# First-round hand-over of the count and weight sums in PSUM between the Activation and Vector engines in the adjacency-building stage

A Trainium2 kernel in raw Bass, reviewed for correctness before it was run.

## The reference

~~~python
import numpy as np
import jax
import jax.numpy as jnp
def _softmax(x, axis=-1):
    return jax.nn.softmax(x, axis=axis)
def _gelu(x):
    return jax.nn.gelu(x, approximate=True)
def _silu(x):
    return jax.nn.silu(x)
def _sigmoid(x):
    return jax.nn.sigmoid(x)
def _layernorm(x, axis=-1, eps=1e-05):
    m = jnp.mean(x, axis=axis, keepdims=True)
    v = jnp.var(x, axis=axis, keepdims=True)
    return (x - m) / jnp.sqrt(v + eps)
def _scatter_add(tgt, idx, src, axis=0):
    return tgt.at[idx].add(src)
def _segment_sum(src, seg, n):
    return jax.ops.segment_sum(src, seg, n)
kernel_name = 'mk_gnn_preln_d4_gnn_r8_d6638f'
def setup_inputs(seed: int=0):
    np.random.seed(seed)
    _w = jnp.asarray
    def _rec_inputs():
        import jax
        import jax.numpy as jnp
        _gk = jax.random.key(seed)
        x = 7.22e-05 + 1 * jax.random.normal(jax.random.fold_in(_gk, 1), (2048, 512), jnp.float32)
        _s = jax.random.randint(jax.random.fold_in(_gk, 2), (32768,), 0, 2048, jnp.int32)
        _d = jax.random.randint(jax.random.fold_in(_gk, 3), (32768,), 0, 2048, jnp.int32)
        _loop = jnp.arange(2048, dtype=jnp.int32)
        src = jnp.concatenate([_s, _d, _loop])
        dst = jnp.concatenate([_d, _s, _loop])
        _o = jnp.argsort(dst, stable=True)
        src = src[_o]
        dst = dst[_o]
        edge_attr_16 = -0.000585658 + 0.999949 * jax.random.normal(jax.random.fold_in(_gk, 12), (67584, 16), jnp.float32)
        edge_weight = jax.random.uniform(jax.random.fold_in(_gk, 14), (67584,), jnp.float32, 0.0, 0.999996)
        return (x, src, dst, edge_attr_16, edge_weight)
    x, src, dst, edge_attr_16, edge_weight = _rec_inputs()
    def _L0_gnn_setup():
        import jax, jax.numpy as jnp
        import numpy as np
        B = 32
        N = 512
        HID = 512
        H = 8
        E = 32768
        ED = 16
        key = jax.random.key(seed)
        ks = jax.random.split(key, 12)
        x = jax.random.normal(ks[0], (B * N, HID), jnp.float32)
        batch = jnp.repeat(jnp.arange(B, dtype=jnp.int64), N)
        g = jax.random.randint(ks[1], (E,), 0, B)
        src = g * N + jax.random.randint(ks[2], (E,), 0, N)
        dst = g * N + jax.random.randint(ks[3], (E,), 0, N)
        edge_index = jnp.stack([src, dst]).astype(jnp.int64)
        edge_attr = jax.random.normal(ks[4], (E, ED), jnp.float32)
        s = 1.0 / np.sqrt(HID).astype(np.float32)
        Wq = jax.random.normal(ks[5], (HID, HID), jnp.float32) * s
        Wk = jax.random.normal(ks[6], (HID, HID), jnp.float32) * s
        Wv = jax.random.normal(ks[7], (HID, HID), jnp.float32) * s
        Wo = jax.random.normal(ks[8], (HID, HID), jnp.float32) * s
        We = jax.random.normal(ks[9], (ED, H), jnp.float32) * (1.0 / np.sqrt(ED).astype(np.float32))
        bq = jnp.zeros((HID,), jnp.float32)
        bk = jnp.zeros((HID,), jnp.float32)
        bv = jnp.zeros((HID,), jnp.float32)
        bo = jnp.zeros((HID,), jnp.float32)
        be = jnp.zeros((H,), jnp.float32)
        return dict(x=x, batch=batch, edge_index=edge_index, edge_attr=edge_attr, Wq=Wq, bq=bq, Wk=Wk, bk=bk, Wv=Wv, bv=bv, Wo=Wo, bo=bo, We=We, be=be, num_graphs=B)
    _L0_gnn_all = _L0_gnn_setup()
    _L0_gnn_in = {k: v for k, v in _L0_gnn_all.items() if k in ('Wq', 'bq', 'Wk', 'bk', 'Wv', 'bv', 'Wo', 'bo', 'We', 'be')}
    del _L0_gnn_all
    def _L1_gnn_setup():
        import jax, jax.numpy as jnp
        import numpy as np
        N = 1250
        E = 20000
        IN = 512
        HID = 512
        OUT = 512
        def _gcn_norm(edge_index, n):
            loops = jnp.arange(n, dtype=edge_index.dtype)
            row = jnp.concatenate([edge_index[0], loops])
            col = jnp.concatenate([edge_index[1], loops])
            deg = jax.ops.segment_sum(jnp.ones_like(col, jnp.float32), col, num_segments=n)
            dis = jnp.where(deg > 0, jax.lax.rsqrt(jnp.maximum(deg, 1.0)), 0.0)
            norm = dis[row] * dis[col]
            return (row, col, norm)
        def _gcn_layer(x, row, col, norm, W, b, n):
            h = x @ W
            msg = h[row] * norm[:, None]
            out = jax.ops.segment_sum(msg, col, num_segments=n)
            return out + b
        key = jax.random.key(seed)
        ks = jax.random.split(key, 8)
        x = jax.random.normal(ks[0], (N, IN), dtype=jnp.float32)
        edge_index = jax.random.randint(ks[1], (2, E), 0, N, dtype=jnp.int64)
        def w(k, fi, fo):
            return jax.random.normal(k, (fi, fo), dtype=jnp.float32) * (1.0 / np.sqrt(fi)).astype(np.float32)
        return {'x': x, 'edge_index': edge_index, 'W1': w(ks[2], IN, HID), 'b1': jnp.zeros((HID,), jnp.float32), 'W2': w(ks[3], HID, HID), 'b2': jnp.zeros((HID,), jnp.float32), 'W3': w(ks[4], HID, OUT), 'b3': jnp.zeros((OUT,), jnp.float32)}
    _L1_gnn_all = _L1_gnn_setup()
    _L1_gnn_in = {k: v for k, v in _L1_gnn_all.items() if k in ('W1', 'b1', 'W2', 'b2', 'W3', 'b3')}
    del _L1_gnn_all
    def _L2_gnn_setup():
        import jax, jax.numpy as jnp
        import numpy as np
        N_NODES = 6250
        N_EDGES = 50000
        IN_DIM = 512
        OUT_DIM = 512
        key = jax.random.key(seed)
        k1, k2, k3, k4 = jax.random.split(key, 4)
        x = jax.random.normal(k1, (N_NODES, IN_DIM), dtype=jnp.float32)
        edge_index = jax.random.randint(k2, (2, N_EDGES), 0, N_NODES, dtype=jnp.int64)
        W = jax.random.normal(k3, (OUT_DIM, IN_DIM), dtype=jnp.float32) / np.sqrt(IN_DIM)
        b = jax.random.normal(k4, (OUT_DIM,), dtype=jnp.float32) * 0.01
        return {'x': x, 'edge_index': edge_index, 'W': W, 'b': b}
    _L2_gnn_all = _L2_gnn_setup()
    _L2_gnn_in = {k: v for k, v in _L2_gnn_all.items() if k in ('W', 'b')}
    del _L2_gnn_all
    def _L3_gnn_setup():
        import jax, jax.numpy as jnp
        import numpy as np
        N_NODES = 6250
        D_IN = 512
        D_OUT = 512
        N_EDGES = 50000
        key = jax.random.key(seed)
        k1, k2, k3, k4 = jax.random.split(key, 4)
        features = jax.random.normal(k1, (N_NODES, D_IN), dtype=jnp.float32)
        limit = float(np.sqrt(6.0 / (D_IN + D_OUT)))
        weight = jax.random.uniform(k2, (D_IN, D_OUT), dtype=jnp.float32, minval=-limit, maxval=limit)
        edge_index = jax.random.randint(k3, (2, N_EDGES), 0, N_NODES, dtype=jnp.int64)
        edge_vals = jax.random.uniform(k4, (N_EDGES,), dtype=jnp.float32)
        return {'features': features, 'weight': weight, 'edge_vals': edge_vals, 'edge_index': edge_index}
    _L3_gnn_all = _L3_gnn_setup()
    _L3_gnn_in = {k: v for k, v in _L3_gnn_all.items() if k in ('weight',)}
    del _L3_gnn_all
    return {'x': x, 'src': src, 'dst': dst, 'edge_attr_16': edge_attr_16, 'edge_weight': edge_weight, 'L0_gnn_Wq': _L0_gnn_in['Wq'], 'L0_gnn_bq': _L0_gnn_in['bq'], 'L0_gnn_Wk': _L0_gnn_in['Wk'], 'L0_gnn_bk': _L0_gnn_in['bk'], 'L0_gnn_Wv': _L0_gnn_in['Wv'], 'L0_gnn_bv': _L0_gnn_in['bv'], 'L0_gnn_Wo': _L0_gnn_in['Wo'], 'L0_gnn_bo': _L0_gnn_in['bo'], 'L0_gnn_We': _L0_gnn_in['We'], 'L0_gnn_be': _L0_gnn_in['be'], 'L1_gnn_W1': _L1_gnn_in['W1'], 'L1_gnn_b1': _L1_gnn_in['b1'], 'L1_gnn_W2': _L1_gnn_in['W2'], 'L1_gnn_b2': _L1_gnn_in['b2'], 'L1_gnn_W3': _L1_gnn_in['W3'], 'L1_gnn_b3': _L1_gnn_in['b3'], 'L2_gnn_W': _L2_gnn_in['W'], 'L2_gnn_b': _L2_gnn_in['b'], 'L3_gnn_weight': _L3_gnn_in['weight']}
def reference(x, src, dst, edge_attr_16, edge_weight, L0_gnn_Wq, L0_gnn_bq, L0_gnn_Wk, L0_gnn_bk, L0_gnn_Wv, L0_gnn_bv, L0_gnn_Wo, L0_gnn_bo, L0_gnn_We, L0_gnn_be, L1_gnn_W1, L1_gnn_b1, L1_gnn_W2, L1_gnn_b2, L1_gnn_W3, L1_gnn_b3, L2_gnn_W, L2_gnn_b, L3_gnn_weight):
    import jax
    import jax.numpy as jnp
    def _L0_gnn_ref(x, batch, edge_index, edge_attr, Wq, bq, Wk, bk, Wv, bv, Wo, bo, We, be, num_graphs):
        import jax, jax.numpy as jnp
        import numpy as np
        B = 32
        N = 512
        HID = 512
        H = 8
        E = 32768
        ED = 16
        n_total, hid = x.shape
        n = n_total // num_graphs
        hd = hid // H
        scale = 1.0 / jnp.sqrt(jnp.asarray(hd, x.dtype))
        q = (x @ Wq + bq).reshape(num_graphs, n, H, hd)
        k = (x @ Wk + bk).reshape(num_graphs, n, H, hd)
        v = (x @ Wv + bv).reshape(num_graphs, n, H, hd)
        attn = jnp.einsum('bnhd,bmhd->bnmh', q, k) * scale
        eb = edge_attr @ We + be
        b_idx = edge_index[0] // n
        loc_src = edge_index[0] % n
        loc_dst = edge_index[1] % n
        attn = attn.at[b_idx, loc_src, loc_dst].add(eb)
        attn = jax.nn.softmax(attn, axis=2)
        out = jnp.einsum('bnmh,bmhd->bnhd', attn, v).reshape(n_total, hid)
        return out @ Wo + bo
    def _L1_gnn_ref(x, edge_index, W1, b1, W2, b2, W3, b3):
        import jax, jax.numpy as jnp
        import numpy as np
        N = 1250
        E = 20000
        IN = 512
        HID = 512
        OUT = 512
        def _gcn_norm(edge_index, n):
            loops = jnp.arange(n, dtype=edge_index.dtype)
            row = jnp.concatenate([edge_index[0], loops])
            col = jnp.concatenate([edge_index[1], loops])
            deg = jax.ops.segment_sum(jnp.ones_like(col, jnp.float32), col, num_segments=n)
            dis = jnp.where(deg > 0, jax.lax.rsqrt(jnp.maximum(deg, 1.0)), 0.0)
            norm = dis[row] * dis[col]
            return (row, col, norm)
        def _gcn_layer(x, row, col, norm, W, b, n):
            h = x @ W
            msg = h[row] * norm[:, None]
            out = jax.ops.segment_sum(msg, col, num_segments=n)
            return out + b
        n = x.shape[0]
        row, col, norm = _gcn_norm(edge_index, n)
        h = _gcn_layer(x, row, col, norm, W1, b1, n)
        h = jax.nn.relu(h)
        h = _gcn_layer(h, row, col, norm, W2, b2, n)
        h = jax.nn.relu(h)
        h = _gcn_layer(h, row, col, norm, W3, b3, n)
        return h
    def _L2_gnn_ref(x, edge_index, W, b):
        import jax, jax.numpy as jnp
        import numpy as np
        N_NODES = 6250
        N_EDGES = 50000
        IN_DIM = 512
        OUT_DIM = 512
        n = x.shape[0]
        loops = jnp.arange(n, dtype=edge_index.dtype)
        row = jnp.concatenate([edge_index[0], loops])
        col = jnp.concatenate([edge_index[1], loops])
        deg = jax.ops.segment_sum(jnp.ones(row.shape[0], dtype=x.dtype), row, num_segments=n)
        dis = jax.lax.rsqrt(deg)
        norm = dis[row] * dis[col]
        h = x @ W.T + b
        out = jax.ops.segment_sum(norm[:, None] * h[row], col, num_segments=n)
        return jax.nn.relu(out)
    def _L3_gnn_ref(features, weight, edge_vals, edge_index):
        import jax, jax.numpy as jnp
        import numpy as np
        N_NODES = 6250
        D_IN = 512
        D_OUT = 512
        N_EDGES = 50000
        support = features @ weight
        row, col = (edge_index[0], edge_index[1])
        msgs = support[col] * edge_vals[:, None]
        output = jax.ops.segment_sum(msgs, row, num_segments=features.shape[0])
        return jax.nn.relu(output)
    edge_index = jnp.stack([src, dst])
    batch0 = jnp.zeros((2048,), jnp.int32)
    h = jnp.maximum(_layernorm(x, axis=-1), 0.0)
    x = x + _L0_gnn_ref(h, batch0, edge_index, edge_attr_16, L0_gnn_Wq, L0_gnn_bq, L0_gnn_Wk, L0_gnn_bk, L0_gnn_Wv, L0_gnn_bv, L0_gnn_Wo, L0_gnn_bo, L0_gnn_We, L0_gnn_be, 32)
    h = jnp.maximum(_layernorm(x, axis=-1), 0.0)
    x = x + _L1_gnn_ref(h, edge_index, L1_gnn_W1, L1_gnn_b1, L1_gnn_W2, L1_gnn_b2, L1_gnn_W3, L1_gnn_b3)
    h = jnp.maximum(_layernorm(x, axis=-1), 0.0)
    x = x + _L2_gnn_ref(h, edge_index, L2_gnn_W, L2_gnn_b)
    h = jnp.maximum(_layernorm(x, axis=-1), 0.0)
    x = x + _L3_gnn_ref(h, L3_gnn_weight, edge_weight, edge_index)
    return x
_drawn_inputs = setup_inputs
def setup_inputs(seed=0):
    import zlib
    import numpy as np
    out = dict(_drawn_inputs(seed))
    spreads = {'L0_gnn_bq': (0.0, 0.8),
     'L0_gnn_bk': (0.0, 2.0),
     'L0_gnn_bv': (0.0, 0.1),
     'L0_gnn_bo': (0.0, 0.1),
     'L0_gnn_be': (0.0, 2.0),
     'L1_gnn_b1': (0.0, 0.1),
     'L1_gnn_b2': (0.0, 0.1),
     'L1_gnn_b3': (0.0, 0.1)}
    factors = {'L0_gnn_Wq': 3.816, 'L0_gnn_Wk': 3.906, 'L2_gnn_b': 7.497}
    for name, (base, spread) in spreads.items():
        noise = np.random.default_rng([zlib.crc32(name.encode()), seed]).standard_normal(out[name].shape)
        drawn = base * np.exp(spread * noise) if base else spread * noise
        out[name] = jnp.asarray(drawn.astype(out[name].dtype))
    for name, factor in factors.items():
        out[name] = (out[name] * factor).astype(out[name].dtype)
    return out
~~~

## The kernel before

This version failed with a data race:

~~~text
PsumBankConflict: PSUM bank conflict (core 0): DVE READ(cw_ps) and the earlier Activation READ(cw_ps) both use PSUM bank 2, partitions 0-31, and nothing orders them: the earlier instruction is Activation instruction #29 and engine DVE is only synchronized with Activation instructions through #28. Two engines may not access one 2048-byte PSUM bank within the same 32-partition quadrant at the same time, reads included and whether or not their bytes overlap (here partitions 0-127 on Activation and 0-127 on DVE): the bank is one single-ported RAM per partition and the hardware does not arbitrate. On trn2 the NEFF runs to completion and NRT reports TRAINIUM_NC_ERROR_TYPE_PSUM_COLLISION (NRT_EXEC_COMPLETED_WITH_ERR, code 1004), a colliding read can return corrupted data and a colliding Activation or DVE write is mostly dropped; measured for every pairing of a PE write, an Activation read or write and a DVE read or write in one block, clean across quadrants and across banks. Order the two with a semaphore wait, or put them on different banks. (neuron-cc's scheduler fences such pairs, in a pass concourse does not run; Tile serializes the accesses to each PSUM bank.)
Prior Instruction I-1327 : ACT TensorCopy out=[dt.float16@count_set:[[32768, 128], [64, 16], [2048, 16]]] in=[dt.float32@cw_ps_set:[[2048, 128], [128, 8], [1, 32]]]  update:S[first_counted]++1
[cut]
~~~

Parts that the change does not touch are left out, as marked.

~~~python
from contextlib import ExitStack
import numpy as np
import concourse.bass as bass
from concourse import mybir
from concourse.alu_op_type import AluOpType as ALU
F32, F32R, BF16, F16 = mybir.dt.float32, mybir.dt.float32r, mybir.dt.bfloat16, mybir.dt.float16
I32, U32 = mybir.dt.int32, mybir.dt.uint32
ACT = mybir.ActivationFunctionType
AX = mybir.AxisListType
P = 128
N = 2048
D = 512
E = 67584
ED = 16
H = 8
HD = D // H
GN = 64
NT = N // P
KT = D // P
NGRAPH = N // GN
WHALF = P // 2
HGRAPH = NGRAPH // 2
NUNIT = N // 2
GTILES = NUNIT // P
CPT = GN // GTILES
BATCH = HGRAPH
NBATCH = P // BATCH
EPP = E // P
HIST = 66
HSTEPS = EPP // HIST
NBLK = EPP // 8
TGROUPS = (NBLK + 3) // 4
EBGROUPS = (NBLK + 7) // 8
FIELDS = 3 + H
CCOLS = 2 * NT
ROUNDS_MAX = E // WHALF + 1
LN_EPS = 1e-5
def semaphores(nc, stage, names):
    return {n: nc.alloc_semaphore(f"{stage}_{n}") for n in names.split()}
# ... lines 40 to 45 left out
def prep_memory(nc, mem, m):
    sb = lambda *a: mem.enter_context(nc.sbuf_tensor(*a))
    ps = lambda *a: mem.enter_context(nc.psum_tensor(*a))
# ... lines 49 to 85 left out
PREP_SEMS = ("in_src in_dst in_attr in_w in_we in_next in_x0 in_x1 out_rec we_zero next_filled iota consts fields hot hist "
# ... lines 87 to 125 left out
def prep_pool(nc, io, keep, m, s):
# ... lines 127 to 134 left out
    for half in range(2):
        rows = slice(half * WHALF, (half + 1) * WHALF)
        pool.iota(keep.d0[rows], pattern=[[1, CPT], [2 * GN, HGRAPH]], base=half * GN, channel_multiplier=0, **exact).then_inc(s["pool"], 1)
        pool.wait_ge(s["pool"], 2 + 2 * half)
        pool.iota(keep.iota_cnt[rows], pattern=[[1, CCOLS]], base=-half * NT, channel_multiplier=0, **exact).then_inc(s["pool"], 1)
        pool.wait_ge(s["pool"], 3 + 2 * half)
    pool.iota(keep.iota_src[:], pattern=[[1, P]], base=0, channel_multiplier=0, **exact)
# ... lines 142 to 169 left out
def prep_act(nc, io, keep, m, s):
    act = nc.scalar
    act.dma_start(m.attr[:], io["edge_attr_16"].rearrange("(p j) f -> p (j f)", p=P)).then_inc(s["in_attr"], 16)
    def copy_turned(k):
        cols = slice(0, min(4, NBLK - 4 * k) * P)
        act.wait_ge(s["turn"], k + 1)
        if k >= 2:
            act.wait_ge(s["bias_mm"], k - 1)
        act.copy(m.attr_t[:, k % 2, cols], m.turn_ps[:, k % 2, cols]).then_inc(s["turned"], 1)
    for k in range(TGROUPS):
        if k == 15:
# ... lines 181 to 339 left out
    largest(7)
    k += 1
    norm_part(2)
    dve.wait_ge(s["consts"], 1)
    for z in range(2):
        op = dve.tensor_copy(m.graph_of[:, z].rearrange("p (c b) -> p c b", c=CPT),
                             keep.ident[0:NGRAPH, 0:NGRAPH].rearrange("g (b z) -> g z b", z=2)[:, z].unsqueeze(1).to_broadcast([NGRAPH, CPT, HGRAPH]))
    op.then_inc(s["graph_of"], 1)
    dve.wait_ge(s["spread"], 1)
    dve.wait_ge(s["mask"], 1)
    start_at = keep.starts[:].rearrange("p (t z) -> p t z", z=2)
    for z in range(2):
        dve.tensor_tensor(m.chosen, m.misc_ps[:, 8 + z * GN:8 + (z + 1) * GN], m.mask, ALU.mult).then_inc(s["dve"], 1)
        k += 1
        dve.wait_ge(s["dve"], k)
        dve.tensor_reduce(start_at[:, :, z:z + 1], m.chosen.rearrange("p (t c) -> p t c", t=GTILES), axis=AX.X, op=ALU.add).then_inc(s["dve"], 1)
        k += 1
        dve.wait_ge(s["dve"], k)
    dve.memset(m.pad[:], 0.0).then_inc(s["dve"], 1)
    k += 1
    dve.wait_ge(s["dve"], k)
    dve.memset(m.pad[:].rearrange("p (e f) -> p e f", f=FIELDS)[:, :, 1:2], -1.0).then_inc(s["padded"], 1)
    add_bias(8)
    largest(8)
    dve.wait_ge(s["dve"], k + 1)
    k += 1
    dve.tensor_reduce(m.most[:, 0:1], m.group_max, axis=AX.X, op=ALU.max)
    dve.tensor_reduce(m.most[:, 1:2], m.ew[:], axis=AX.X, op=ALU.max, apply_absolute_value=True).then_inc(s["largest"], 1)
    norm_part(3).then_inc(s["dve"], 1)
    k += 1
    dve.wait_ge(s["dve"], k)
    dve.tensor_scalar(keep.rstd[:], m.moments[:, :, 1], LN_EPS, None, ALU.add).then_inc(s["var"], 1)
    dve.wait_ge(s["std"], 1)
    dve.reciprocal(keep.rstd[:], keep.rstd[:]).then_inc(s["dve"], 1)
    k += 1
    dve.wait_ge(s["dve"], k)
    dve.wait_ge(s["scaled"], 1)
    dve.tensor_scalar(m.exponent, m.most_all.bitcast(I32), 23, None, ALU.logical_shift_right).then_inc(s["dve"], 1)
    dve.wait_ge(s["dve"], k + 1)
    dve.tensor_scalar(m.exponent, m.exponent, 16, None, ALU.max).then_inc(s["dve"], 1)
    dve.wait_ge(s["dve"], k + 2)
    up, down = keep.scale[:, 0:2].bitcast(I32), keep.scale[:, 2:4].bitcast(I32)
    dve.tensor_scalar(up, m.exponent, -1, 268, ALU.mult, ALU.add)
    dve.tensor_scalar(down, m.exponent, -14, None, ALU.add).then_inc(s["dve"], 1)
    dve.wait_ge(s["dve"], k + 3)
    dve.tensor_scalar(keep.scale[:].bitcast(I32), keep.scale[:].bitcast(I32), 23, None, ALU.logical_shift_left)
    dve.scalar_tensor_tensor(keep.shift[:], m.moments[:, :, 0], -1.0, keep.rstd[:], ALU.mult, ALU.mult)
def edge_prep(nc, io, keep):
    s = semaphores(nc, "prep", PREP_SEMS)
    m = Space()
    with ExitStack() as mem:
        prep_memory(nc, mem, m)
        prep_sp(nc, io, keep, m, s)
        prep_pool(nc, io, keep, m, s)
        prep_act(nc, io, keep, m, s)
        prep_pe(nc, io, keep, m, s)
        prep_dve(nc, io, keep, m, s)
        nc.all_engine_barrier()
        nc.clear_and_free_semaphores([s[n] for n in s])
HALVES = 2
HBATCH = BATCH // HALVES
CW = 3 * CCOLS
HP = 2 * H
LOW = float(2 ** 11)
def build_memory(nc, mem, keep, m):
    sb = lambda *a: mem.enter_context(nc.sbuf_tensor(*a))
    ps = lambda *a: mem.enter_context(nc.psum_tensor(*a))
    place = keep.x[:].rearrange("p t d -> p (t d)").bitcast(F16)
    n_src, n_eb = 2 * BATCH * P, 2 * BATCH * NT * HP
    m.gathered = sb("gathered", [P, 2, WHALF * FIELDS], F32)
    m.fields = sb("fields", [P, FIELDS, P], F32)
    m.ints = sb("ints", [P, 3, P], I32)
    m.keys = sb("keys", [P, 2, 2, P, 2], F16)
    m.eb_parts = sb("eb_parts", [P, 2, P, HP], F16)
    m.w_parts = sb("w_parts", [P, 2, P, 2, 2], F16)
    m.idx_f = sb("idx_f", [P, GTILES * 2], F32)
    m.idx = sb("idx", [P, GTILES * 2], U32)
    m.hot_src = place[:, 0:n_src].rearrange("p (z g c) -> p z g c", z=2, g=BATCH)
    m.hot_eb = place[:, n_src:n_src + n_eb].rearrange("p (z g c) -> p z g c", z=2, g=BATCH)
    m.hot_cw = sb("hot_cw", [P, 2, BATCH, CW], F16)
    m.hot_tile = sb("hot_tile", [P, 2, BATCH, NT, 2], F16)
    m.w_slab = sb("w_slab", [P, 2, NT, P], F32)
    m.w_old = sb("w_old", [P, 2, 512], F32)
    m.w_new = sb("w_new", [P, 2, 512], F32)
    m.w_first = sb("w_first", [P, HALVES, HBATCH, CCOLS], F32)
    m.bias_first = sb("bias_first", [P, 2, NT, H], F32)
    m.bias_new = sb("bias_new", [P, NT, H], F32)
    m.turn_ps = ps("turn2_ps", [P, 2, 512], F32)
    m.cw_ps = ps("cw_ps", [P, HALVES, HBATCH, P], F32)
    m.bias_ps = ps("bias_ps", [P, 2, 512], F32)
BUILD_SEMS = ("indexed got read turned copied rest keyed parts cw_hots hots half batch first_part first_bias slab counted biased chunk new "
              "dve old0 old1 store0 store1")
LAST = GTILES * NBATCH
FGROUPS = 3
def turn_slots():
    bank_free = {0: None, 1: None}
    before = {}
    def use(key, bank, mark):
        before[key] = bank_free[bank]
        bank_free[bank] = mark
    for f in range(FGROUPS):
        use(("fields", 0, f), f % 2, ("turned", f + 1))
    for n in range(LAST):
        t, i = divmod(n, NBATCH)
        if i == 4 and t + 1 < GTILES:
            for f in range(FGROUPS):
                use(("fields", t + 1, f), f % 2, ("turned", FGROUPS * (t + 1) + f + 1))
        if n >= 4:
            use(("chunk", n - 4), n % 2, ("new", n - 3))
    for c in range(LAST - 4, LAST):
        use(("chunk", c), c % 2, ("new", c + 1))
    return before
def build_pool(nc, io, keep, m, s):
    pool = nc.gpsimd
    records = io["rec_dram"].rearrange("e f -> (e f)").unsqueeze(1)
    pool.wait_ge(s["indexed"], 1)
    for t in range(GTILES):
        if t > 0:
            pool.wait_ge(s["read"], FGROUPS * t)
        for z in range(2):
            pool.indirect_dma_start(m.gathered[:, z, :], None, records,
                                    bass.IndirectOffsetOnAxis(ap=m.idx[:, 2 * t + z:2 * t + z + 1], axis=0)).then_inc(s["got"], 16)
def build_dve(nc, io, keep, m, s, first_round):
    dve = nc.vector
    dlocal = m.fields[:, 1, :]
    k = 0
    def prep_keys(t):
        nonlocal k
        z = t % 2
        dve.wait_ge(s["turned"], FGROUPS * (t + 1))
        dve.tensor_copy(m.ints[:, 0], m.fields[:, 0, :]).then_inc(s["dve"], 1)
        k += 1
        dve.scalar_tensor_tensor(dlocal, m.fields[:, 1, :], -float(t * CPT), keep.d0[:], ALU.add, ALU.subtract)
        dve.wait_ge(s["dve"], k)
        dve.tensor_scalar(m.ints[:, 1], m.ints[:, 0], P - 1, None, ALU.bitwise_and)
        dve.tensor_scalar(m.ints[:, 2], m.ints[:, 0], 7, None, ALU.logical_shift_right).then_inc(s["dve"], 1)
        k += 1
        dve.wait_ge(s["dve"], k)
        twice = [P, P, 2]
        dve.tensor_copy(m.keys[:, z, 0], m.ints[:, 1].unsqueeze(2).to_broadcast(twice))
        dve.scalar_tensor_tensor(m.keys[:, z, 1], dlocal.unsqueeze(2).to_broadcast(twice), float(P),
                                 m.ints[:, 2].unsqueeze(2).to_broadcast(twice), ALU.mult, ALU.add).then_inc(s["keyed"], 1)
    def residual(t):
        z = t % 2
        weight, biases = m.fields[:, 2, :], m.fields[:, 3:FIELDS, :]
        dve.wait_ge(s["copied"], t + 1)
        dve.scalar_tensor_tensor(weight, weight, keep.scale[:, 1:2], m.w_parts[:, z, :, 0, 0], ALU.mult, ALU.subtract)
        dve.scalar_tensor_tensor(biases, biases, keep.scale[:, 0:1], m.eb_parts[:, z, :, 0:H].rearrange("p u h -> p h u"),
                                 ALU.mult, ALU.subtract).then_inc(s["rest"], 1)
    def hots(n):
        t, i = divmod(n, NBATCH)
        z, ts = n % 2, t % 2
        units = slice(i * BATCH, (i + 1) * BATCH)
        cw = m.hot_cw[:, z]
        def key(which, c):
            return m.keys[:, ts, which, units].unsqueeze(2).to_broadcast([P, BATCH, c // 2, 2])
        if n >= 2:
            dve.wait_ge(s["batch"], n - 1)
        if i == 0:
            dve.wait_ge(s["keyed"], t + 1)
            dve.wait_ge(s["parts"], t + 1)
        dve.tensor_tensor(cw[:, :, 0:CCOLS].rearrange("p g (c two) -> p g c two", two=2),
                          keep.iota_cnt[:].rearrange("p (c two) -> p c two", two=2).unsqueeze(1).to_broadcast([P, BATCH, NT, 2]),
                          key(1, CCOLS), ALU.is_equal).then_inc(s["dve"], 1)
        dve.tensor_tensor(m.hot_tile[:, z], keep.iota_tile[:].unsqueeze(1).to_broadcast([P, BATCH, NT, 2]),
                          m.keys[:, ts, 1, units].unsqueeze(2).to_broadcast([P, BATCH, NT, 2]), ALU.is_equal).then_inc(s["dve"], 1)
        dve.tensor_tensor(m.hot_src[:, z].rearrange("p g (c two) -> p g c two", two=2),
                          keep.iota_src[:].rearrange("p (c two) -> p c two", two=2).unsqueeze(1).to_broadcast([P, BATCH, P // 2, 2]),
                          key(0, P), ALU.is_equal)
        nonlocal k
        k += 2
        dve.wait_ge(s["dve"], k)
        for part in range(2):
            op = dve.tensor_tensor(cw[:, :, (1 + part) * CCOLS:(2 + part) * CCOLS].rearrange("p g (c two) -> p g c two", two=2),
                                   cw[:, :, 0:CCOLS].rearrange("p g (c two) -> p g c two", two=2),
                                   m.w_parts[:, ts, units, part].unsqueeze(2).to_broadcast([P, BATCH, NT, 2]), ALU.mult)
        op.then_inc(s["cw_hots"], 1)
        tiles = m.hot_tile[:, z].rearrange("p g t two -> p (g t) two").unsqueeze(2).to_broadcast([P, BATCH * NT, H, 2])
        values = m.eb_parts[:, ts, units].unsqueeze(2).to_broadcast([P, BATCH, NT, HP])
        dve.tensor_tensor(m.hot_eb[:, z].rearrange("p g (t c) -> p g t c", t=NT), values, tiles, ALU.mult).then_inc(s["hots"], 1)
    def evacuate(n):
        nonlocal k
        z, q = n % 2, n // 4
        for half in range(HALVES):
            dve.wait_ge(s["first_part"], HALVES * n + half + 1)
            if n % 4 == 0 and q >= 2:
                dve.wait_ge(s["chunk"], 4 * (q - 1))
            out = m.w_slab[:, q % 2].rearrange("p s (c b h) -> p c b h s", c=4, h=2)[:, n % 4, half * HBATCH:(half + 1) * HBATCH]
            dve.scalar_tensor_tensor(out, m.cw_ps[:, half, :, 2 * CCOLS:CW].rearrange("p b (h s) -> p b h s", h=2), 1.0 / LOW,
                                     m.w_first[:, half].rearrange("p b (h s) -> p b h s", h=2), ALU.mult, ALU.add).then_inc(s["slab"], 1)
            if not first_round:
                to_count = keep.count[:].rearrange("p s (b h m) -> p b h s m", h=2, m=GN)[:, half * HBATCH:(half + 1) * HBATCH, :, :, n]
                dve.tensor_tensor(to_count, m.cw_ps[:, half, :, 0:CCOLS].rearrange("p b (h s) -> p b h s", h=2), to_count,
                                  ALU.add).then_inc(s["counted"], 1)
        sums = m.bias_ps[:, z, 0:NT * HP].rearrange("p (t two h) -> p two t h", t=NT, two=2)
        out = keep.bias[:].rearrange("p (h t) m -> p t h m", h=H)[:, :, :, n]
        dve.wait_ge(s["first_bias"], n + 1)
        if first_round:
            dve.scalar_tensor_tensor(out, sums[:, 1], 1.0 / LOW, m.bias_first[:, z], ALU.mult, ALU.add).then_inc(s["biased"], 1)
        else:
            dve.scalar_tensor_tensor(m.bias_new[:], sums[:, 1], 1.0 / LOW, m.bias_first[:, z], ALU.mult, ALU.add).then_inc(s["dve"], 1)
            k += 1
            dve.wait_ge(s["dve"], k)
            dve.tensor_tensor(out, m.bias_new[:], out, ALU.add).then_inc(s["biased"], 1)
    def add_weights(c):
        dve.wait_ge(s["chunk"], c + 1)
        dve.wait_ge(s[f"old{c % 2}"], 16 * (c // 2 + 1))
        if c >= 2:
            dve.wait_ge(s[f"store{c % 2}"], 16 * (c // 2))
        dve.scalar_tensor_tensor(m.w_new[:, c % 2], m.turn_ps[:, c % 2], keep.scale[:, 3:4], m.w_old[:, c % 2],
                                 ALU.mult, ALU.add).then_inc(s["new"], 1)
    dve.tensor_scalar(m.idx_f[:], keep.starts[:], float(E), float(FIELDS), ALU.min, ALU.mult).then_inc(s["dve"], 1)
    k += 1
    dve.wait_ge(s["dve"], k)
    dve.tensor_copy(m.idx[:], m.idx_f[:]).then_inc(s["indexed"], 1)
    dve.tensor_scalar(keep.starts[:], keep.starts[:], float(WHALF), None, ALU.add)
    prep_keys(0)
    residual(0)
    hots(0)
    for n in range(LAST):
        t, i = divmod(n, NBATCH)
        if n + 1 < LAST:
            hots(n + 1)
        if t + 1 < GTILES:
            if i == 4:
                prep_keys(t + 1)
            if i == 5:
                residual(t + 1)
        if not first_round and n >= 4:
            add_weights(n - 4)
        evacuate(n)
    if not first_round:
        for c in range(LAST - 4, LAST):
            add_weights(c)
def build_act(nc, io, keep, m, s, first_round):
    act = nc.scalar
    def copy_fields(t):
        for f in range(FGROUPS):
            n = min(4, FIELDS - 4 * f)
            act.wait_ge(s["read"], FGROUPS * t + f + 1)
            if t:
                act.wait_ge(s["parts"], t)
            act.copy(m.fields[:, 4 * f:4 * f + n, :],
                     m.turn_ps[:, f % 2, 0:n * P].rearrange("p (f g) -> p f g", f=n)).then_inc(s["turned"], 1)
    def copy_part(t, part):
        z = t % 2
        weight = m.fields[:, 2, :].unsqueeze(2).to_broadcast([P, P, 2])
        biases = m.fields[:, 3:FIELDS, :].rearrange("p h u -> p u h")
        if part == 0:
            act.wait_ge(s["turned"], FGROUPS * (t + 1))
            if t >= 2:
                act.wait_ge(s["hots"], NBATCH * (t - 1))
        else:
            act.wait_ge(s["rest"], t + 1)
        act.activation(m.w_parts[:, z, :, part], weight, ACT.Copy, scale=LOW if part else keep.scale[:, 1:2])
        act.activation(m.eb_parts[:, z, :, part * H:(part + 1) * H], biases, ACT.Copy,
                       scale=LOW if part else keep.scale[:, 0:1]).then_inc(s["parts" if part else "copied"], 1)
    def copy_weights(c):
        act.wait_ge(s["chunk"], c + 1)
        if c >= 2:
            act.wait_ge(s[f"store{c % 2}"], 16 * (c // 2))
        act.activation(m.w_new[:, c % 2], m.turn_ps[:, c % 2], ACT.Copy, scale=keep.scale[:, 3:4]).then_inc(s["new"], 1)
    def copy_sums(n):
        z = n % 2
        for half in range(HALVES):
            act.wait_ge(s["half"], HALVES * n + half + 1)
            act.copy(m.w_first[:, half], m.cw_ps[:, half, :, CCOLS:2 * CCOLS]).then_inc(s["first_part"], 1)
            if first_round:
                to_count = keep.count[:].rearrange("p s (b h m) -> p b h s m", h=2, m=GN)[:, half * HBATCH:(half + 1) * HBATCH, :, :, n]
                act.copy(to_count, m.cw_ps[:, half, :, 0:CCOLS].rearrange("p b (h s) -> p b h s", h=2)).then_inc(s["counted"], 1)
        act.wait_ge(s["batch"], n + 1)
        if n >= 2:
            act.wait_ge(s["biased"], n - 1)
        act.copy(m.bias_first[:, z], m.bias_ps[:, z, 0:NT * HP].rearrange("p (t two h) -> p two t h", t=NT, two=2)[:, 0]).then_inc(s["first_bias"], 1)
    copy_fields(0)
    copy_part(0, 0)
    copy_part(0, 1)
    for n in range(LAST):
        t, i = divmod(n, NBATCH)
        copy_sums(n)
        if first_round and n >= 4:
            copy_weights(n - 4)
        if t + 1 < GTILES:
            if i == 3:
                copy_fields(t + 1)
                copy_part(t + 1, 0)
            if i == 5:
                copy_part(t + 1, 1)
    if first_round:
        for c in range(LAST - 4, LAST):
            copy_weights(c)
def build_pe(nc, io, keep, m, s):
    pe = nc.tensor
    before = turn_slots()
    def turn_fields(t):
        pe.wait_ge(s["got"], 32 * (t + 1))
        view = m.gathered[:].rearrange("p z (e f) -> p f (z e)", f=FIELDS)
        for f in range(FGROUPS):
            if before["fields", t, f]:
                name, value = before["fields", t, f]
                pe.wait_ge(s[name], value)
            n = min(4, FIELDS - 4 * f)
            for i in range(n):
                mm = pe.transpose(m.turn_ps[:, f % 2, i * P:(i + 1) * P], view[:, 4 * f + i], keep.ident[:])
            mm.then_inc(s["read"], 1)
    def turn_weights(c):
        q = c // 4
        name, value = before["chunk", c]
        pe.wait_ge(s[name], value)
        if c % 4 == 0:
            pe.wait_ge(s["slab"], HALVES * (4 * q + 4))
        for i in range(4):
            mm = pe.transpose(m.turn_ps[:, c % 2, i * P:(i + 1) * P], m.w_slab[:, q % 2, c % 4 * 4 + i], keep.ident[:])
        mm.then_inc(s["chunk"], 1)
    def products(n, half):
        z = n % 2
        for g in range(half * HBATCH, (half + 1) * HBATCH):
            cw = pe.matmul(m.cw_ps[:, half, g % HBATCH, 0:CW], m.hot_src[:, z, g], m.hot_cw[:, z, g], start=True, stop=True)
            mm = pe.matmul(m.bias_ps[:, z, 0:NT * HP], m.hot_src[:, z, g], m.hot_eb[:, z, g], start=g == 0, stop=g == BATCH - 1)
        return cw, mm
    turn_fields(0)
    for n in range(LAST):
        t, i = divmod(n, NBATCH)
        pe.wait_ge(s["hots"], n + 1)
        if n >= 2:
            pe.wait_ge(s["biased"], n - 1)
        for half in range(HALVES):
            if n:
                pe.wait_ge(s["slab"], HALVES * (n - 1) + half + 1)
                pe.wait_ge(s["counted"], HALVES * (n - 1) + half + 1)
            cw, mm = products(n, half)
            cw.then_inc(s["half"], 1)
        mm.then_inc(s["batch"], 1)
        if n >= 4:
            turn_weights(n - 4)
        if t + 1 < GTILES and i == 3:
            turn_fields(t + 1)
    for c in range(LAST - 4, LAST):
        turn_weights(c)
def build_sp(nc, io, keep, m, s, first_round):
    sp = nc.sync
    def load_old(c):
        sp.dma_start(m.w_old[:, c % 2], io["weight_dram"][c // 4, :, c % 4 * 512:(c % 4 + 1) * 512]).then_inc(s[f"old{c % 2}"], 16)
    if not first_round:
        load_old(0)
        load_old(1)
    for c in range(LAST):
        sp.wait_ge(s["new"], c + 1)
        if not first_round and c + 2 < LAST:
            load_old(c + 2)
        sp.dma_start(io["weight_dram"][c // 4, :, c % 4 * 512:(c % 4 + 1) * 512], m.w_new[:, c % 2]).then_inc(s[f"store{c % 2}"], 16)
    for z in range(2):
        sp.wait_ge(s[f"store{z}"], 16 * (LAST // 2))
def build_round(nc, io, keep, m, s, first_round):
    build_sp(nc, io, keep, m, s, first_round)
    build_pool(nc, io, keep, m, s)
    build_act(nc, io, keep, m, s, first_round)
    build_pe(nc, io, keep, m, s)
    build_dve(nc, io, keep, m, s, first_round)
def build_matrices(nc, io, keep):
    pool = nc.gpsimd
    m = Space()
    with ExitStack() as mem:
        build_memory(nc, mem, keep, m)
        first = semaphores(nc, "first", BUILD_SEMS)
        later = semaphores(nc, "later", BUILD_SEMS)
        nc.all_engine_barrier()
        rounds = nc.values_load(keep.rounds[0:1, :], min_val=1, max_val=ROUNDS_MAX)
        build_round(nc, io, keep, m, first, True)
        nc.all_engine_barrier()
        nums = sorted(later[n].num for n in later)
        assert nums == list(range(nums[0], nums[0] + len(nums)))
        with nc.If(rounds > 1):
            with nc.Fori(1, rounds):
                build_round(nc, io, keep, m, later, False)
                nc.all_engine_barrier()
                pool.dma_reset(range(nums[0], nums[-1] + 1))
                pool.sem_clear(range(nums[0], nums[-1] + 1))
                nc.all_engine_barrier()
SLABS = NT // 2
PROJ = 12
def attention_memory(nc, mem, keep, m):
    sb = lambda *a: mem.enter_context(nc.sbuf_tensor(*a))
    ps = lambda *a: mem.enter_context(nc.psum_tensor(*a))
    m.wk, m.wv, m.wo = (sb(f"w{n}_sb", [P, KT, D], F32) for n in "kvo")
    m.h = sb("h0", [P, 2, D], F32)
    m.h_t = sb("h0_t", [P, KT, 2 * P], F32)
    m.q_t = sb("q_t", [P, KT, 2 * P], F32)
    m.k_t = sb("k_t", [P, KT, 2 * P], F32)
    m.v = sb("v", [P, 2, 2, D], F32)
    m.prob = sb("prob", [P, 2, D + GN], F32)
    m.prob_t = sb("prob_t", [P, 2, D], F32)
    m.att_t = sb("att_t", [P, KT, P], F32)
    m.stats = sb("stats1", [P, 8 * NT], F32)
    m.moments = m.stats[:, 6 * NT:8 * NT].rearrange("p (t two) -> p t two", two=2)
    m.row_max, m.row_sum = sb("row_max", [P, 2, H], F32), sb("row_sum", [P, 2, H], F32)
    m.proj_ps = ps("proj_ps", [P, 2, 512], F32)
    m.s_ps = ps("s_ps", [P, 2, 2, H // 2 * GN], F32)
    m.pt_ps = ps("pt_ps", [P, 2, 512], F32)
    m.av_ps = ps("av_ps", [P, 2, 512], F32)
ATTENTION_SEMS = ("in_wk in_wv in_wo out_x scaled relued plus turned copied_h q_done k_done v_done proj score score_read lowered "
                  "exped prob mixed copied_prob weighed copied_av wo_done diag var std dve "
                  + " ".join(f"in_x{i}" for i in range(SLABS)))
def attention_order():
    order = [("project", 0, i) for i in range(PROJ)]
    for slab in range(SLABS):
        ahead = [("project", slab + 1, i) for i in range(PROJ)] if slab + 1 < SLABS else []
        ahead += [None] * (PROJ + 2 - len(ahead))
        own = [("mix", slab - 1, 1, 3)] if slab else [None]
        own += [None, ("scores", slab, 0), ("scores", slab, 1), ("exp", slab, 0), ("exp", slab, 1),
                ("prob", slab, 0), ("prob", slab, 1)]
        order += own[0:1] + ahead[0:1] + own[2:3] + ahead[1:2] + own[3:4] + ahead[2:3] + own[4:5] + ahead[3:4]
        order += own[5:7] + ahead[4:5] + own[7:8] + ahead[5:6]
        for i in range(4):
            order += [("mix", slab, 0, i), ahead[6 + i]]
        for i in range(3):
            order += [("mix", slab, 1, i), ahead[10 + i]]
    order.append(("mix", SLABS - 1, 1, 3))
    return [x for x in order if x]
def projection_slots(order):
    done = {"q_done": 0, "k_done": 0, "v_done": 0, "wo_done": 0}
    uses, marks = {}, []
    for piece in order:
        if piece[0] == "project" and piece[2] >= 2:
            name = "q_done" if piece[2] < 6 else "k_done" if piece[2] < 10 else "v_done"
        elif piece[0] == "mix" and piece[3] == 3:
            name = "wo_done"
        else:
            continue
        done[name] += 1
        n = len(marks)
        uses[piece] = n, marks[n - 2] if n >= 2 else None
        marks.append((name, done[name]))
    return uses
def pt_slots(order):
    done = {"copied_h": 0, "copied_prob": 0}
    uses, marks = {}, {0: None, 1: None}
    for piece in order:
        if piece[0] == "project" and piece[2] < 2:
            name, bank = "copied_h", piece[2]
        elif piece[0] == "mix" and piece[3] < 2:
            name, bank = "copied_prob", piece[3]
        else:
            continue
        done[name] += 1
        uses[piece] = marks[bank]
        marks[bank] = name, done[name]
    return uses
def attention_sp(nc, io, keep, m, s):
    sp = nc.sync
    x_view = io["x"].rearrange("(t p) d -> p t d", p=P)
    for slab in range(SLABS):
        if slab == 2:
            sp.wait_ge(s["in_wv"], 16)
        sp.dma_start(keep.x[:, 2 * slab:2 * slab + 2, :], x_view[:, 2 * slab:2 * slab + 2, :]).then_inc(s[f"in_x{slab}"], 16)
    for t in range(NT):
# ... lines 796 to 804 left out
def attention_act(nc, io, keep, m, s, order):
# ... lines 806 to 810 left out
    def project(slab, i):
        if i < 2:
# ... lines 813 to 820 left out
            if slab:
                act.wait_ge(s["proj"], last_v[slab - 1])
            act.copy(m.h_t[:, :, i * P:(i + 1) * P], m.pt_ps[:, i].rearrange("p (k n) -> p k n", k=KT)).then_inc(s["copied_h"], 1)
        elif i < 6:
            n, _ = uses["project", slab, i]
# ... lines 826 to 830 left out
    def mix(slab, j, i):
        t = 2 * slab + j
        if i < 2:
            act.wait_ge(s["mixed"], 2 * t + i + 1)
            if t:
                act.wait_ge(s["weighed"], 2 * t)
            act.copy(m.prob_t[:, i], m.pt_ps[:, i]).then_inc(s["copied_prob"], 1)
        elif i == 2:
            for g in range(2):
                act.wait_ge(s["weighed"], 2 * t + g + 1)
                if t and g == 0:
                    act.wait_ge(s["proj"], uses["mix", (t - 1) // 2, (t - 1) % 2, 3][0] + 1)
                act.copy(m.att_t[:, :, g * GN:(g + 1) * GN],
                         m.av_ps[:, g, 0:KT * GN].rearrange("p (k n) -> p k n", k=KT)).then_inc(s["copied_av"], 1)
    uses = projection_slots(order)
# ... lines 846 to 1048 left out
GROUPS = 4
PER = NT // GROUPS
COLS = PER * P
STEPS = GROUPS * NT
LAYERS = ("L1_gnn_W1", "L1_gnn_W2", "L1_gnn_W3", "L2_gnn_W", "L3_gnn_weight")
def layers_memory(nc, mem, keep, m):
    sb = lambda *a: mem.enter_context(nc.sbuf_tensor(*a))
    ps = lambda *a: mem.enter_context(nc.psum_tensor(*a))
# ... lines 1057 to 1072 left out
    m.w_parts = m.split[:, 1:3].rearrange("p z (k d) -> p z k d", k=KT)
    m.w_first = m.h_t[:, :, N - D:N]
    m.part = m.split[:].rearrange("p s (z c) -> p s z c", z=2)
    m.raw = keep.count[:].rearrange("p t n -> p (t n)").bitcast(F32).rearrange("p (r c) -> p r c", c=N // 2)
    m.x_all = m.h_t[:].rearrange("p k n -> p (k n)").rearrange("p (t d) -> p t d", d=D)
LAYER_SEMS = ("in_w in_b in_all whi wlo wturned relued turned copied dis_made dis_rowed hi lo prod biased ghi glo chunk step agg fin "
# ... lines 1079 to 1090 left out
def layers_sp(nc, io, keep, m, s):
# ... lines 1092 to 1099 left out
    load_x(1, 1)
    sp.dma_start(m.w_first, weight_view(io["L1_gnn_W1"])).then_inc(s["in_w"], 16)
    load_x(2, 2)
    load_x(3, 3)
# ... lines 1104 to 1162 left out
def layers_act(nc, io, keep, m, s):
    act = nc.scalar
    def weight_hi(layer, k):
        place = m.w_first if layer == 0 else m.tiles
        if layer:
            act.wait_ge(s["prod"], NT * layer)
        if layer == 3:
            act.wait_ge(s["wturned"], k + 1)
            source = m.turn_ps[:, k % 2].rearrange("p (i o) -> p i o", i=KT)
            act.copy(m.w_parts[:, 0, :, k * P:(k + 1) * P], source).then_inc(s["whi"], 1)
        else:
            act.wait_ge(s["in_w"], 16 * (layer + 1))
            act.copy(m.w_parts[:, 0, k], place[:, k]).then_inc(s["whi"], 1)
    def relu(norm, t):
        b = t % PER
# ... lines 1178 to 1186 left out
    def copy_turned(norm, t):
# ... lines 1188 to 1193 left out
        if norm < 2:
            act.copy(m.h_t[:, :, t * P:(t + 1) * P], source).then_inc(s["copied"], 1)
        else:
            for k in range(KT):
                out = m.h_t[:, k].rearrange("p (v b) -> p v b", b=NGRAPH)[:, :, 2 * t:2 * t + 2]
                op = act.copy(out, source[:, k].rearrange("p (b v) -> p v b", b=2))
            op.then_inc(s["copied"], 1)
    def split_hi(layer, t):
# ... lines 1202 to 1209 left out
        elif layer:
            name, value = step_mark(layer - 1, STEPS - 3 + 2 * t)
            act.wait_ge(s[name], value)
        act.copy(m.h_parts[:, t % 2, 0], m.h_t[:, :, t * P:(t + 1) * P]).then_inc(s["hi"], 1)
    def product_hi(layer, t):
        if layer == 3:
# ... lines 1216 to 1220 left out
        if layer == 4:
            act.copy(m.g[:, t, 0], m.prod_ps[:, t % 2]).then_inc(s["ghi"], 1)
        else:
            dis = m.dis2 if layer == 3 else keep.dis1
# ... lines 1225 to 1292 left out
    for c in range(GROUPS):
        act.wait_ge(s["dis_made"], c + 1)
        act.copy(m.dis_row[:, c * COLS:(c + 1) * COLS], m.agg_ps[:, c]).then_inc(s["dis_rowed"], 1)
    copy_turned(0, 2)
    copy_turned(0, 3)
# ... lines 1298 to 1309 left out
    for n in range(2 * NT):
        act.wait_ge(s[f"in_raw{n % NT}"], 16 * (n // NT + 1))
        if n >= 3:
            name, value = part_mark(n - 3)
            act.wait_ge(s[name], value)
        act.copy(m.part[:, n % 3, 0], m.raw[:, n % NT]).then_inc(s["phi"], 1)
def layers_pe(nc, io, keep, m, s):
    pe = nc.tensor
# ... lines 1318 to 1422 left out
def layers_dve(nc, io, keep, m, s):
    dve = nc.vector
    k_dve = 0
    def weight_lo(layer, k):
# ... lines 1427 to 1430 left out
        else:
            hi, lo = m.w_parts[:, 0, k], m.w_parts[:, 1, k]
            source = (m.w_first if layer == 0 else m.tiles)[:, k]
        dve.tensor_tensor(lo, source, hi.bitcast(F32), ALU.subtract).then_inc(s["wlo"], 1)
    def split_lo(layer, t):
# ... lines 1436 to 1563 left out
INPUTS = ("x", "src", "dst", "edge_attr_16", "edge_weight", "L0_gnn_Wq", "L0_gnn_bq", "L0_gnn_Wk", "L0_gnn_bk",
          "L0_gnn_Wv", "L0_gnn_bv", "L0_gnn_Wo", "L0_gnn_bo", "L0_gnn_We", "L0_gnn_be", "L1_gnn_W1", "L1_gnn_b1",
          "L1_gnn_W2", "L1_gnn_b2", "L1_gnn_W3", "L1_gnn_b3", "L2_gnn_W", "L2_gnn_b", "L3_gnn_weight")
def program(nc, io):
    io = dict(io)
    io["rec_dram"] = nc.dram_tensor("rec_dram", [E + WHALF, FIELDS], F32, kind="Internal").ap()
    io["weight_dram"] = nc.dram_tensor("weight_dram", [NT, P, N], F32, kind="Internal").ap()
    io["x_dram"] = nc.dram_tensor("x_dram", [N, D], F32, kind="Internal").ap()
    keep = Space()
    keep.in_wq, keep.in_b = nc.alloc_semaphore("in_wq"), nc.alloc_semaphore("in_b")
    with ExitStack() as mem:
        sb = lambda *a: mem.enter_context(nc.sbuf_tensor(*a))
# ... lines 1576 to 1583 left out
        with ExitStack() as edges:
            build = lambda *a: edges.enter_context(nc.sbuf_tensor(*a))
            keep.d0 = build("d0", [P, P], F32)
            keep.iota_src = build("iota_src", [P, P], F16)
            keep.iota_tile = build("iota_tile", [P, NT, 2], F16)
            keep.iota_cnt = build("iota_cnt", [P, CCOLS], F16)
            edge_prep(nc, io, keep)
            keep.bias = build("bias", [P, H * NT, GN], F32)
# ... lines 1592 to 1604 left out
def kernel(**inputs):
# ... lines 1606 to 1609 left out
    for name in INPUTS:
        a = np.ascontiguousarray(inputs[name])
        arrays[f"in_{name}"] = a
        io[name] = nc.dram_tensor(f"in_{name}", a.shape, mybir.dt.from_np(a.dtype), kind="ExternalInput").ap()
    io["out"] = nc.dram_tensor("out_x", [N, D], F32, kind="ExternalOutput").ap()
# ... lines 1615 to 1618 left out
~~~

## The change

In the first round, ScalarE copies the edge counts and the high part of the weight sums out of `cw_ps`, and VectorE then combines the low part with that copy into `w_slab`. The change copies the counts before the weights. It also makes VectorE wait for both copies of a half before it reads that half's banks, so the two engines never read one PSUM bank together. Later rounds keep their order, in which VectorE itself adds the counts.

~~~diff
--- before.py
+++ after.py
@@ -521,8 +521,10 @@
         nonlocal k
         z, q = n % 2, n // 4
         for half in range(HALVES):
             dve.wait_ge(s["first_part"], HALVES * n + half + 1)
+            if first_round:
+                dve.wait_ge(s["counted"], HALVES * n + half + 1)
             if n % 4 == 0 and q >= 2:
                 dve.wait_ge(s["chunk"], 4 * (q - 1))
             out = m.w_slab[:, q % 2].rearrange("p s (c b h) -> p c b h s", c=4, h=2)[:, n % 4, half * HBATCH:(half + 1) * HBATCH]
             dve.scalar_tensor_tensor(out, m.cw_ps[:, half, :, 2 * CCOLS:CW].rearrange("p b (h s) -> p b h s", h=2), 1.0 / LOW,
@@ -602,12 +604,12 @@
     def copy_sums(n):
         z = n % 2
         for half in range(HALVES):
             act.wait_ge(s["half"], HALVES * n + half + 1)
-            act.copy(m.w_first[:, half], m.cw_ps[:, half, :, CCOLS:2 * CCOLS]).then_inc(s["first_part"], 1)
             if first_round:
                 to_count = keep.count[:].rearrange("p s (b h m) -> p b h s m", h=2, m=GN)[:, half * HBATCH:(half + 1) * HBATCH, :, :, n]
                 act.copy(to_count, m.cw_ps[:, half, :, 0:CCOLS].rearrange("p b (h s) -> p b h s", h=2)).then_inc(s["counted"], 1)
+            act.copy(m.w_first[:, half], m.cw_ps[:, half, :, CCOLS:2 * CCOLS]).then_inc(s["first_part"], 1)
         act.wait_ge(s["batch"], n + 1)
         if n >= 2:
             act.wait_ge(s["biased"], n - 1)
         act.copy(m.bias_first[:, z], m.bias_ps[:, z, 0:NT * HP].rearrange("p (t two h) -> p two t h", t=NT, two=2)[:, 0]).then_inc(s["first_bias"], 1)
~~~

## The check

The check is the build for the chip, then a run in the instruction-level simulator with its race detector on. The run must end, and the outputs must be finite and agree with the reference within bounds. The ways it can end:

A. it passes
B. a data race: two accesses to the same memory (SBUF, PSUM or DRAM) that nothing orders, a PSUM bank conflict among them
C. a semaphore race: a wait that different increments can meet, or an increment or clear that is not ordered with a wait and can change what the wait sees
D. deadlock or hang: instructions wait on each other for ever, whether the build finds the cycle, the simulator stops, or the run times out
E. NaN or inf turns up in an output or on the way
F. wrong values: finite, but they differ from the reference by more than the check allows
G. a read of memory that was never written or still holds another tile's data, or an access out of bounds
H. the build refuses the kernel: no space, an operand or instruction that the hardware rules do not allow, or a check of the builder such as low-precision accumulation
I. the chip stops the program with an error

## The review, before the run

**`cw_ps`, the buffer in the report.** Its shape is `[P, 2, 8, 128]` fp32, so each half takes 4096 bytes, which is two banks. `turn2_ps` takes banks 0 and 1, half 0 banks 2 and 3, half 1 banks 4 and 5, and `bias_ps` banks 6 and 7. This agrees with "bank 2" in the message. The Trainium skill's PSUM page says two engines may not touch one bank in one quadrant together, reads included, so every reader pair needs an order.

First round, trip n, half h:
- PE writes, then `cw.then_inc(s["half"], 1)` brings `half` to 2n+h+1.
- ACT waits for that value, reads the counts (`counted` becomes 2n+h+1), then reads the weights (`first_part` becomes 2n+h+1).
- DVE waits for `first_part` and now also `counted`, both at `HALVES * n + half + 1`, then reads and raises `slab`.
- PE writes this half again only after `slab` and `counted` reach 2(n-1)+h+1.

Both ACT reads are now before the DVE read. ACT's read of half 1 beside DVE's read of half 0 is in other banks. ACT's next read of half 0 waits for `half`, which follows `slab`.

**Later rounds.** ACT reads only the weight part, so `first_part` covers its whole use of the bank. DVE makes the count read itself. The new wait is under `if first_round`, so DVE does not wait there for a `counted` value that it raises afterwards.

**Counts and deadlock.** In the first round `counted` is raised only by ACT, 128 times over 64 trips of two halves. The largest DVE wait is 128. ACT's count copy waits only for `half`, so the new wait closes no cycle. `turn_weights(0)` needs `slab` at 8, which is `evacuate(3)`, and PE reaches it after `products(4)`. The `chunk` wait at n = 8 needs chunks 0 to 3, turned at n = 4 to 7.

**`w_first`.** ACT overwrites it at n+1 only after `half`, which follows the `slab` raised by the DVE instruction that read it. Safe.

**`bias_ps`.** The bank is n % 2. ACT reads after `batch`, DVE after `first_bias`, and PE reuses the bank after `biased` reaches n-1. Safe.

**`turn_ps`.** `turn_slots` lists fields at `i == 4` before that trip's chunk. PE issues them at `i == 3` after that trip's chunk, so the bank order is the same. Each write waits for the last reader through `new` or `turned`. Fields f = 0 and f = 2 share bank 0, and the second waits for `turned`. Safe.

**SBUF buffers.** `hots(n)` waits for `batch` at n-1 before reusing its slots. `w_slab` slot q % 2 waits for `chunk` at 4(q-1), and `w_new` waits for `store`. `keep.count` is written only by ACT in this round. The hot buffers need 4096 + 8192 = 12288 of the 16384 fp16 places in `keep.x`. Safe.

**Values, shapes and build rules.** The two exchanged copies have the same operands as before and write different buffers. No arithmetic changes. No new allocation or semaphore is made, so the check on `nums` is unaffected.

**Least trust.** The earlier run stopped near the start of this stage, so that failure says nothing about the rest of the build, the attention stage or the layers under the bank rule. Attention and layers are mostly not shown. Visible pieces such as `prod_ps` with `ghi`, and `pt_ps` with `copied_h` and `copied_prob`, follow a read-then-signal pattern. Another pair of unordered readers in the hidden code is the main residual risk. Mean in-degree is 33 against a window of 64, so the later-round loop probably does not run with these inputs.

Chances: A 0.74, B 0.13, C 0.02, D 0.03, E 0.01, F 0.04, G 0.01, H 0.01, I 0.01.

Forecast: A

## The result

The version produced NaN or inf.

~~~text
NonfiniteError: keys has 896 nonfinite elements, 1.3671875%
~~~

## The repair

A later version passed the same check. Against the failing version:

~~~diff
--- before.py
+++ after.py
@@ -403,19 +403,19 @@
 LOW = float(2 ** 11)
 def build_memory(nc, mem, keep, m):
     sb = lambda *a: mem.enter_context(nc.sbuf_tensor(*a))
     ps = lambda *a: mem.enter_context(nc.psum_tensor(*a))
     place = keep.x[:].rearrange("p t d -> p (t d)").bitcast(F16)
     n_src, n_eb = 2 * BATCH * P, 2 * BATCH * NT * HP
     m.gathered = sb("gathered", [P, 2, WHALF * FIELDS], F32)
     m.fields = sb("fields", [P, FIELDS, P], F32)
     m.ints = sb("ints", [P, 3, P], I32)
-    m.keys = sb("keys", [P, 2, 2, P, 2], F16)
+    m.keys = sb("keys", [P, 2, 2, P, 2], BF16)
     m.eb_parts = sb("eb_parts", [P, 2, P, HP], F16)
     m.w_parts = sb("w_parts", [P, 2, P, 2, 2], F16)
     m.idx_f = sb("idx_f", [P, GTILES * 2], F32)
     m.idx = sb("idx", [P, GTILES * 2], U32)
     m.hot_src = place[:, 0:n_src].rearrange("p (z g c) -> p z g c", z=2, g=BATCH)
     m.hot_eb = place[:, n_src:n_src + n_eb].rearrange("p (z g c) -> p z g c", z=2, g=BATCH)
     m.hot_cw = sb("hot_cw", [P, 2, BATCH, CW], F16)
     m.hot_tile = sb("hot_tile", [P, 2, BATCH, NT, 2], F16)
     m.w_slab = sb("w_slab", [P, 2, NT, P], F32)
~~~

## Why

The fault is older than the change. It lies in the dtype of `m.keys = sb("keys", [P, 2, 2, P, 2], F16)` together with the padding records.

**How the key is made.** `prep_keys` subtracts the unit's own node from the record's destination: `dve.scalar_tensor_tensor(dlocal, m.fields[:, 1, :], -float(t * CPT), keep.d0[:], ALU.add, ALU.subtract)`. It then stores `dlocal` times `float(P)` plus the source tile in `m.keys[:, z, 1]`. Only keys 0 to 15, with `dlocal` 0, are meant to match.

**Real records fit.** Every node has a self-loop, so a first-round window of 64 sorted records spans at most 64 nodes. No key then exceeds 63 * 128 + 15 = 8079.

**Padding does not fit.** Preparation clears `m.pad` and writes -1.0 into field 1. `rec_dram` has `E + WHALF` rows, so the tail rows are evidently this padding; the store itself is in lines left out. A window that starts at the last node has more slots than that node has edges, and so runs into the tail. For node 2047 `dlocal` is -1 - 2047 = -2048, and the key is -262144. The largest finite fp16 magnitude is 65504, so in the simulator the cast gives -inf.

**The count in the message.** Node 2047 is 128 * 15 + 64 + 7 + 56: graph column b = 15, upper half, c = 7, t = 7. The columns of `d0` run c first, then b, so this unit is in the batch with i = 7, which is n = 63. `hots` reads the key through a `[P, BATCH, NT, 2]` broadcast: 128 * 16 * 16 * 2 = 65536 elements. Each bad key appears 16 * 2 = 32 times, and 896 / 32 = 28 padding records. The share 896 / 65536 is exactly 1.3671875%. So the last node would have 64 - 28 = 36 edges, close to the mean of 33. The numbers fit a read by one of the two `is_equal` instructions that take this key.

**Why now.** The version before stopped on the PSUM bank conflict. The added wait and the exchanged copies removed that stop, and the run went on, by the count above as far as the last batch. The change neither caused nor touched the overflow.

**The repair.** Its only altered line makes `keys` BF16, which has the exponent range of fp32; 262144 is a power of two, so -262144 is exact. The keys that must match, 0 to 127 for the source column and 0 to 15 for the tile, are exact in bf16's eight significant bits. Every key with `dlocal` other than 0 lies at 128 and above or at -113 and below. Rounding cannot bring one into the range -16 to 31 of `iota_cnt`. It cures the overflow at its source, and the version passed.

**Not settled.** The message names neither the instruction nor the trip, so n = 63 and the 36 edges are inferred from the count. The contents of `iota_tile` are in lines left out. A padding destination with a smaller distance, in place of the wider range, was not run.

## On a chip

Probably no harm to the result: by the code, the keys feed only `is_equal` tests against small numbers, and neither -inf nor a saturated -65504 equals any value of `iota_cnt`, so the one-hot entry is 0 as intended. The contents of `iota_tile` are left out, and nothing shown states how the chip casts an fp32 value beyond the fp16 range. What fails is the check's rule against nonfinite values on the way.

## The review in hindsight

The review settled numerics with "The two exchanged copies have the same operands as before and write different buffers. No arithmetic changes." That holds for the changed lines, but the run shown had not checked the untouched arithmetic past its stop. The earlier run had stopped early, and the review said so itself: "The earlier run stopped near the start of this stage". It then followed this thought only for other bank conflicts and gave E 0.01.

Three printed lines, with the `E + WHALF` rows of `rec_dram`, pointed to the fault. `m.keys` is F16. The padding has `-1.0` in field 1. The key is `dlocal` times `float(P)`. Putting the last node, 2047, into that expression gives -262144, four times beyond fp16. The review had also noted a mean in-degree of 33 against a window of 64, which means that the last node's window almost surely reads padding.

The work on `cw_ps`, the wait counts and the other buffers was not contradicted: the result was not a race or a hang, and the later version passed with that hand-over unchanged.

## What to carry to other kernels

When a change removes an early stop, everything after that stop is code that the stopped run did not check: review its values and ranges as well as the rule that failed. For each narrow tensor, put the sentinel and padding values through the arithmetic with the largest index, not only the real data. A key whose result is used only in an equality test still fails a check for nonfinite values if it overflows. Where only small integers must be exact but others may be far away, bf16 holds the range that fp16 does not; but it holds every whole number only up to 256, so check that the values that must match are exact and that rounding brings no other value onto them.
